# A change to a kernel

A Trainium2 kernel in raw Bass. Each change is traced through the code before it is run; then its result is given, and at the end why.

## The inputs

From the reference program:

~~~python
kernel_name = 'mk_hybrid_d1_jaxref_r8_7645d6'
~~~

The reference program's inputs, by name, type and shape:

~~~text
L0_attn_a_x: float32 [8, 256, 128]
L0_attn_a_Wq: float32 [128, 128]
L0_attn_a_Wk: float32 [128, 128]
L0_attn_a_Wv: float32 [128, 128]
L0_attn_a_Wo: float32 [128, 128]
L0_attn_b_qkv_w: float32 [384, 128]
L0_attn_b_qkv_b: float32 [384]
L0_attn_b_proj_w: float32 [128, 128]
L0_attn_b_proj_b: float32 [128]
L0_ffn_router_w: float32 [64, 128]
L0_ffn_e_bias: float32 [64]
L0_ffn_Wg: float32 [64, 128, 64]
L0_ffn_Wu: float32 [64, 128, 64]
L0_ffn_Wd: float32 [64, 64, 128]
L0_ffn_SWg: float32 [128, 128]
L0_ffn_SWu: float32 [128, 128]
L0_ffn_SWd: float32 [128, 128]
~~~

## The kernel

This version passes the check below. Parts that the changes do not touch are left out, as marked.

~~~python
from contextlib import ExitStack
import concourse.bass as bass
from concourse import mybir
F32 = mybir.dt.float32
F32R = mybir.dt.float32r
ALU = mybir.AluOpType
ACT = mybir.ActivationFunctionType
AX_X = mybir.AxisListType.X
P = 128
B, N = 8, 256
T = B * N
TILES = T // P
H, HD = 16, 8
E, I = 64, 64
PAIRS = E // 2
GROUPS = 4
GT = T // GROUPS
GTILES = GT // P
LT = 2 * GTILES
UNITS = H // 2
CHUNKS = H // 4
MT = N // P
UC = 2 * MT * N
VW = 32
VH = HD + 1
VB = H * VH + VW - VH + 1
R_MAX = 1e6
R_OVER = float(2 ** 20)
A_MOST = 1e12
BIG = float(2 ** 100)
# ... lines 31 to 37 stand in the diff
C_ID, C_HS, C_ROT, C_COS, C_SIN, C_END = 0, 128, 144, 272, 784, 1296
class Steps:
    def __init__(self, eng, sem):
        self.eng, self.sem, self.n = eng, sem, 0
    def do(self, ins):
        ins.then_inc(self.sem, 1)
        self.n += 1
    def sync(self):
        self.eng.wait_ge(self.sem, self.n)
def hybrid(nc, x, consts, wA, wB, bqk, brow, rwT, wexp, out):
    ctx = ExitStack()
    def sem(name):
        return ctx.enter_context(nc.semaphore(name))
    c_d = nc.dram_tensor("routing_coefficients", [E, T], F32, kind="Internal").ap()
    with ctx:
        def keep(name, shape, dt=F32):
            return ctx.enter_context(nc.sbuf_tensor(name, shape, dt))
        X = keep("X", [P, TILES, P])
        cst = keep("cst", [P, P])
        wa = keep("wa", [P, 4 * P])
        wo_b = keep("wo_b", [P, P])
        pb_s = keep("pb_s", [P, P])
        eb_s = keep("eb_s", [P, E])
        rw_s = keep("rw_s", [P, E])
# ... lines 62 to 68 left out
        sel = keep("sel", [P, 4, CHUNKS, 32], F32R)
# ... lines 70 to 72 left out
        ident = cst[:, 0:P]
        ps = ctx.enter_context(nc.psum_tensor("ps", [P, 8 * 512], F32))
        def bank(n, k=1):
            return ps[:, 512 * n:512 * (n + k)]
        with ExitStack() as att:
            def sb(name, shape, dt=F32):
                return att.enter_context(nc.sbuf_tensor(name, shape, dt))
            qt = sb("qt", [P, CHUNKS, T], F32R)
            kt = sb("kt", [P, CHUNKS, T], F32R)
            vt = sb("vt", [P, TILES, VB])
            with ExitStack() as att_a:
                def sa(name, shape, dt=F32):
                    return att_a.enter_context(nc.sbuf_tensor(name, shape, dt))
                gk = sa("gk", [P, CHUNKS, T], F32R)
                gq = sa("gq", [P, T], F32R)
                with ExitStack() as pre:
                    def sp_(name, shape, dt=F32):
                        return pre.enter_context(nc.sbuf_tensor(name, shape, dt))
# ... lines 91 to 110 left out
                XR, RR = 4, 5
                xr = sa("xr", [P, XR, 2 * UC])
                rr = sa("rr", [P, RR, 2 * UC])
                osb = sa("osb", [P, CHUNKS, N])
                rden = sa("rden", [P, MT, H])
                otok = sa("otok", [P, MT, P])
                oT = sa("oT", [P, N])
            with ExitStack() as att_b:
                def sb_(name, shape, dt=F32):
                    return att_b.enter_context(nc.sbuf_tensor(name, shape, dt))
                q2 = [sb_(f"q2{k}", [P, CHUNKS, N], F32R) for k in range(2)]
                mx = sb_("mx", [P, CHUNKS, 4, MT])
                mtok = sb_("mtok", [P, MT, P], F32R)
                mxT = sb_("mxT", [P, N], F32R)
                mxs = sb_("mxs", [P, CHUNKS, P], F32R)
                with ExitStack() as pre_b:
                    def pb_(name, shape, dt=F32):
                        return pre_b.enter_context(nc.sbuf_tensor(name, shape, dt))
# ... lines 129 to 147 left out
                wr = sb_("wr", [P, CHUNKS, 2 * UC])
                o_all = sb_("o_all", [P, CHUNKS, T])
# ... lines 150 to 152 left out
        with ExitStack() as ffn:
            def sb(name, shape, dt=F32):
                return ffn.enter_context(nc.sbuf_tensor(name, shape, dt))
# ... lines 156 to 163 left out
            with ExitStack() as rtr:
                def sr(name, shape, dt=F32):
                    return rtr.enter_context(nc.sbuf_tensor(name, shape, dt))
# ... lines 167 to 234 left out
        s_pv = sem("pv_in_psum")
# ... lines 236 to 252 left out
        s_s1 = sem("b_scores_in_psum")
        s_mx = sem("b_max_read")
        s_ms = sem("b_max_split_ready")
        s_mT = sem("b_maxT_in_psum")
        s_mr = sem("b_maxT_ready")
        s_mq = sem("b_max_rows_in_psum")
        s_q2 = sem("b_shifted_q_ready")
        s_s2 = sem("b_shifted_in_psum")
        s_e = sem("b_weights_ready")
        s_bpv = sem("b_pv_in_psum")
        s_bev = sem("b_pv_copied")
# ... lines 264 to 290 left out
        s_dve = sem("dve_steps")
# ... lines 292 to 301 left out
        def tok(s, m=0, n=N):
            return slice(s * N + m, s * N + m + n)
        def gtok(g):
            return slice(g * GT, (g + 1) * GT)
        @block.sync
        def _(sp):
            x_tiles = x.rearrange("b (m p) d -> p (b m) d", p=P)
            def load_x(g):
                tiles = slice(g * GTILES, (g + 1) * GTILES)
# ... lines 311 to 366 left out
            for c in range(FF_STEPS):
                sp.wait_ge(s_res, FF_STEPS + c + 1)
                tiles = slice(c * GTILES, (c + 1) * GTILES)
# ... lines 370 to 372 left out
        def _(pe):
            def mm(o, l, r, start=True, stop=True, **kw):
                return pe.matmul(o, l, r, start=start, stop=stop, **kw)
            def rows(j):
                return slice(32 * j, 32 * (j + 1))
            def project_a(g):
# ... lines 379 to 381 left out
                for t in range(GTILES):
                    last = pe.transpose(bank(0)[:, t * P:(t + 1) * P], xn[g % 2][:, t, :], ident)
# ... lines 384 to 391 left out
                mm(bank(1), wn[:, 0:P], xT[g % 2][:, :])
                mm(bank(2), wn[:, P:2 * P], xT[g % 2][:, :]).then_inc(s_qk, 1)
                for t in range(GTILES):
                    last = mm(bank(3)[:, t * P:(t + 1) * P], xT[g % 2][:, t * P:(t + 1) * P], wa[:, 2 * P:3 * P])
                last.then_inc(s_v, 1)
            def norms_a(g):
# ... lines 398 to 400 left out
                for k, sq in enumerate((sqq, sqk)):
                    for t in range(GTILES):
                        col = (k * GTILES + t) * H
                        last = mm(bank(0)[:, col:col + H], sq[:, t * P:(t + 1) * P], heads[:, :])
                last.then_inc(s_nrm, 1)
            def select_half(half, steps):
                for n, (table, src) in enumerate(steps):
                    for c in (2 * half, 2 * half + 1):
                        last = mm(bank(4 + c), table[rows(c), :, :].rearrange("p j r -> p (j r)"), src[rows(c), :],
                                  start=(n == 0), stop=(n == len(steps) - 1), tile_position=(32 * c, 0))
                last.then_inc((s_selL, s_selR)[half], 1)
            def select_a(g):
# ... lines 413 to 417 left out
                for k in range(2):
                    for t in range(GTILES):
                        last = pe.transpose(bank(4 + k)[:, t * P:(t + 1) * P],
                                            tab[g % 2][:, (k * GTILES + t) * H:(k * GTILES + t + 1) * H, :]
                                            .bitcast(F32).rearrange("p h r -> p (h r)"), ident)
# ... lines 423 to 438 left out
                for v in range(4):
                    if v == 2:
                        pe.wait_ge(s_outR, 3 * g + 2)
                    last = mm(bank(4 + v), gks[:, v * P:(v + 1) * P], tabT[1][:, :])
# ... lines 443 to 445 left out
                mm(bank(4), gqs[:, :], tabT[0][:, :]).then_inc(s_selL, 1)
            def prepare_a():
                project_a(0)
                norms_a(0)
                for g in range(GROUPS):
                    if g + 1 < GROUPS:
                        project_a(g + 1)
                        norms_a(g + 1)
                    select_a(g)
            def diff(U):
                s, c, j0 = U // UNITS, U % UNITS // 2, 2 * (U % 2)
                if U >= 1:
                    pe.wait_ge(s_N, U)
                for mt in range(MT):
                    for i in range(2):
                        last = mm(bank(i)[:, mt * N:(mt + 1) * N], kt[rows(j0 + i), c, tok(s, mt * P, P)],
                                  qt[rows(j0 + i), c, tok(s)], tile_position=(32 * (j0 + i), 0))
                last.then_inc(s_D, 1)
            def recip(U):
                s, c, j0 = U // UNITS, U % UNITS // 2, 2 * (U % 2)
                if U >= 1:
                    pe.wait_ge(s_X, U)
                for mt in range(MT):
                    for i in range(2):
# ... lines 470 to 481 stand in the diff
            def pv_a(s, c):
                C = CHUNKS * s + c
# ... lines 484 to 490 stand in the diff
                    pe.wait_ge(s_ores, s)
                for m in range(MT):
                    for c in range(CHUNKS):
                        last = pe.transpose(bank(6 + m)[:, c * P:(c + 1) * P], osb[:, c, m * P:(m + 1) * P], ident)
                last.then_inc(s_oP, 1)
            def o_transposed(s):
                pe.wait_ge(s_on, s + 1)
                for m in range(MT):
                    last = pe.transpose(bank(6)[:, m * P:(m + 1) * P], otok[:, m, :], ident)
                last.then_inc(s_oT, 1)
            def o_projected(s):
                pe.wait_ge(s_oTs, s + 1)
                for m in range(MT):
                    last = mm(bank(7)[:, m * P:(m + 1) * P], oT[:, m * P:(m + 1) * P], wa[:, 3 * P:4 * P])
                last.then_inc(s_wo, 1)
            def samples_a():
                diff(0)
                recip(0)
                for s in range(B + 2):
                    for u in range(UNITS):
                        U = s * UNITS + u
                        if U + 1 < B * UNITS:
                            diff(U + 1)
                            recip(U + 1)
                        if u % 2 == 0 and 0 <= 4 * s - 5 + u // 2 < CHUNKS * B:
                            C = 4 * s - 5 + u // 2
                            pv_a(C // CHUNKS, C % CHUNKS)
                        if 2 <= s:
                            if u == 3:
                                o_token_major(s - 2)
                            elif u == 5:
                                o_transposed(s - 2)
                            elif u == 7:
                                o_projected(s - 2)
            def rope_tables():
                pe.wait_ge(s_perm, 1)
                mm(bank(5), perm[:, 0, :], cstb[:, C_COS:C_COS + GT])
                mm(bank(6), perm[:, 0, :], cstb[:, C_SIN:C_SIN + GT])
                for r in range(2):
                    last = mm(bank(7)[:, 2 * r:2 * r + 2], perm[:, r, :], bqk_s[:, :])
                last.then_inc(s_nat, 1)
            def project_b(g):
# ... lines 533 to 536 left out
                for t in range(GTILES):
                    last = pe.transpose(bank(0)[:, t * P:(t + 1) * P], b_xn[g % 2][:, t, :], ident)
# ... lines 539 to 544 left out
                mm(bank(1), w2[:, 0, 0, :], b_xT[g % 2][:, :])
                mm(bank(2), w2[:, 0, 1, :], b_xT[g % 2][:, :]).then_inc(s_p1, 1)
                mm(bank(3), w2[:, 1, 0, :], b_xT[g % 2][:, :])
                mm(bank(0), w2[:, 1, 1, :], b_xT[g % 2][:, :]).then_inc(s_p2, 1)
                pe.wait_ge(s_u, 2 * g + 1)
                for t in range(GTILES):
                    last = mm(bank(1)[:, t * P:(t + 1) * P], b_xT[g % 2][:, t * P:(t + 1) * P], wb[:, 2 * P:3 * P])
                last.then_inc(s_v, 1)
            def select_b(g):
                pe.wait_ge(s_hi, GROUPS + g + 1)
                pe.wait_ge(s_lo, GROUPS + g + 1)
                q_steps = ((sel[:, S_QH], b_qh[g % 2]), (sel[:, S_QL], b_ql[g % 2]))
                k_steps = ((sel[:, S_KH], b_kh[g % 2]), (sel[:, S_KL], b_kl[g % 2]))
                L0, R0 = 4 * GROUPS + 2 * g, 3 * GROUPS + 2 * g
                pe.wait_ge(s_outL, L0)
                select_half(0, q_steps)
                pe.wait_ge(s_outR, R0)
                select_half(1, q_steps)
                pe.wait_ge(s_outL, L0 + 1)
                select_half(0, k_steps)
                pe.wait_ge(s_outR, R0 + 1)
                select_half(1, k_steps)
            def prepare_b():
                rope_tables()
                project_b(0)
                pe.wait_ge(s_natc, 2)
                for g in range(GROUPS):
# ... lines 572 to 631 stand in the diff
                        pe.wait_ge(s_on, B + 2 * c + 1)
                    elif c >= 2:
                        pe.wait_ge(s_on, B + 2 * c - 2)
                    for r in range(8):
                        last = pe.transpose(bank(4 * (c % 2) + r // 4)[:, r % 4 * P:(r % 4 + 1) * P],
                                            o_all[:, c, :].rearrange("p (l r) -> p r l", r=16)[:, 8 * half + r, :],
                                            ident)
                    last.then_inc(s_oP, 1)
                def projected(c):
                    pe.wait_ge(s_on, B + 2 * c + 2)
                    for j in range(4):
                        last = pe.transpose(bank(4 * (c % 2) + 2)[:, j * P:(j + 1) * P], b_otok[c % 2][:, j, :], ident)
                    last.then_inc(s_oT, 1)
                    pe.wait_ge(s_oTs, B + c + 1)
                    if c >= 2:
                        pe.wait_ge(s_ores, B + c - 1)
                    for j in range(4):
# ... lines 649 to 655 stand in the diff
                        projected(c - 1)
                    token_major(c, 1)
                projected(CHUNKS - 1)
            def logits(f, i):
                for g in range(2):
                    pe.wait_ge(s_fxn, lap(f, i, g))
                    for j in range(GTILES):
                        last = pe.transpose(bank(4 * g + 2)[:, j * P:(j + 1) * P], f_xn[g][:, j, :], ident)
                    last.then_inc(s_fxnT, 1)
                for g in range(2):
                    pe.wait_ge(s_fxT, lap(f, i, g))
                    pe.wait_ge(s_ch, lap(f, i, g) - 2 + CR_GRP)
                    for j in range(GTILES):
                        last = mm(bank(4 * g + 3)[:, j * E:(j + 1) * E], f_xT[g][:, j * P:(j + 1) * P], rw_s[:, :])
                    last.then_inc(s_lg, 1)
            def coefs_transposed(f, i):
                for g in range(2):
                    pe.wait_ge(s_cf, 2 * f + i + 1)
                    for j in range(GTILES):
                        last = pe.transpose(bank(4 * g + 3)[0:E, j * P:(j + 1) * P],
                                            coef[:, g * GTILES + j, :], ident)
                    last.then_inc(s_cT, 1)
            def prepare_f(f):
                if f == 0:
# ... lines 680 to 685 left out
                for c in range(FF_STEPS):
                    if c == 3:
                        pe.wait_ge(s_ch, lap(f, 1, 0) + CR_GRP)
                    mm(bank(c), zr[:, 0:P], zr[:, :], start=True, stop=False, skip_group_check=True)
            def experts(f):
                s0 = (PAIRS + 1) * FF_STEPS * f
                w0 = (PAIRS + 1) * f
                def y(n, slot, chunk):
                    pe.wait_ge(s_hl, n + CR_HL)
                    hi, lo = hh[chunk], hl[chunk]
                    for k, (l, r) in enumerate(((whi[slot], hi), (whi[slot], lo), (wlo[slot], hi))):
                        last = mm(bank(chunk), l[:, 2 * P:3 * P], r[:, :], start=False, stop=False,
                                  skip_group_check=True)
                    last.then_inc(s_yd, 1)
                def gate_up(n, slot, chunk, first):
                    cols = slice(chunk * FF_TOK, (chunk + 1) * FF_TOK)
                    hi, lo = whi[slot], wlo[slot]
                    for b, read, done in ((0, s_sg, s_g), (1, s_h1, s_u_)):
                        if not first:
                            pe.wait_ge(read, n - 1)
                        for k, (l, r) in enumerate(((hi, xh), (hi, xl), (lo, xh))):
                            last = mm(bank(4 + 2 * (chunk % 2) + b), l[:, b * P:(b + 1) * P], r[:, cols],
# ... lines 708 to 724 left out
                for c in range(FF_STEPS):
                    pe.wait_ge(s_yT, FF_STEPS * f + c + 1)
                    for j in range(GTILES):
                        last = pe.transpose(bank(4 + c)[:, j * P:(j + 1) * P],
                                            yT[:, (c * GTILES + j) * P:(c * GTILES + j + 1) * P], ident)
# ... lines 730 to 753 left out
        def _(act):
# ... lines 755 to 758 left out
            def project_a(g):
                act.wait_ge(s_xnT, g + 1)
                act.activation(xT[g % 2][:, :], bank(0), ACT.Copy).then_inc(s_xT, 1)
# ... lines 762 to 765 left out
                act.activation(sqk[:, :], bank(2), ACT.Square, scale=-0.5).then_inc(s_sq, 1)
                act.activation(qh[g % 2][:, :], bank(1), ACT.Copy)
                act.activation(kh[g % 2][:, :], bank(2), ACT.Copy).then_inc(s_hi, 1)
# ... lines 769 to 771 left out
                act.activation(vt[:, g * GTILES:(g + 1) * GTILES, 0:H * VH]
                               .rearrange("p t (h c) -> p t h c", c=VH)[:, :, :, 0:HD],
                               bank(3).rearrange("p (t h d) -> p t h d", t=GTILES, d=HD), ACT.Copy).then_inc(s_vc, 1)
            def select_a(g):
                act.wait_ge(s_tT, g + 1)
                act.activation(tabT[0][:, :], bank(4), ACT.Copy).then_inc(s_tq, 1)
                left = bank(4, 2).rearrange("p (c n) -> p c n", c=2)
                act.wait_ge(s_selL, 4 * g + 1)
                act.activation(qt[:, 0:2, gtok(g)], left, ACT.Identity, bias=qbias[:, 0:1]).then_inc(s_outL, 1)
                act.wait_ge(s_selL, 4 * g + 2)
                act.activation(kt[:, 0:2, gtok(g)], left, ACT.Identity, bias=kbias[:, 0:1]).then_inc(s_outL, 1)
                act.wait_ge(s_selL, 4 * g + 3)
                act.activation(gk[:, 0:2, gtok(g)], left, ACT.Copy).then_inc(s_outL, 1)
                act.wait_ge(s_selL, 4 * g + 4)
                act.activation(gq[:, gtok(g)], bank(4), ACT.Copy).then_inc(s_outL, 1)
# ... lines 787 to 796 left out
            def samples_a():
                def logs(C, scale, bias, power):
                    w = rr[:, C % RR, :]
                    act.wait_ge(s_S, C + 1)
                    if bias is None:
                        st.do(act.activation(w, w, ACT.Ln))
                    else:
                        st.do(act.activation(w, w, ACT.Ln, scale=scale, bias=bias))
                    st.sync()
                    act.activation(w, w, ACT.Exp, scale=power).then_inc(s_W, 1)
                for half in range(2 * B):
                    even, odd = 2 * half, 2 * half + 1
                    e, o = rr[:, even % RR, :], rr[:, odd % RR, :]
                    act.wait_ge(s_X, 2 * (even + 1))
                    if even >= RR:
                        act.wait_ge(s_pv, even - RR + 1)
                    act.activation(e, xr[:, even % XR, :], ACT.Sqrt, bias=one_c[:, 0:1])
                    act.activation(xr[:, even % XR, :], xr[:, even % XR, :], ACT.Sqrt).then_inc(s_R, 1)
                    act.wait_ge(s_P, half + 1)
                    act.activation(o, o, ACT.Sqrt).then_inc(s_R, 1)
                    act.preload_act_table_set("natural_log_exp_and_others")
                    if half >= 1:
                        logs(odd - 2, 2.0, one_c[:, 0:1], -1.0)
                    logs(even, 1.0, None, -2.0)
                logs(CHUNKS * B - 1, 2.0, one_c[:, 0:1], -1.0)
            def rope_tables():
                act.wait_ge(s_nat, 1)
                act.wait_ge(s_sgn, 1)
                act.activation(cos_s[:, :], bank(5), ACT.Copy)
                act.activation(sin_s[:, :], bank(6), ACT.Copy, scale=sgn[:, 0:1]).then_inc(s_natc, 1)
            def project_b(g):
                G = GROUPS + g
                act.wait_ge(s_xnT, G + 1)
                act.activation(b_xT[g % 2][:, :], bank(0), ACT.Copy).then_inc(s_xT, 1)
            def highs_b(g):
                for k, hi in enumerate((b_qh, b_kh)):
                    act.wait_ge(s_rope, 2 * g + k + 1)
                    last = act.activation(hi[g % 2][:, :], rope[k][:, :], ACT.Copy)
                last.then_inc(s_hi, 1)
            def select_b(g):
                left = bank(4, 2).rearrange("p (c n) -> p c n", c=2)
                act.wait_ge(s_selL, 4 * GROUPS + 2 * g + 1)
                act.activation(qt[:, 0:2, gtok(g)], left, ACT.Copy).then_inc(s_outL, 1)
                act.wait_ge(s_selL, 4 * GROUPS + 2 * g + 2)
                act.activation(kt[:, 0:2, gtok(g)], left, ACT.Identity, bias=kbias[:, 0:1]).then_inc(s_outL, 1)
            def prepare_b():
                for g in range(GROUPS):
                    norm_std(1, g)
                project_b(0)
                rope_tables()
                for g in range(GROUPS):
                    if g + 1 < GROUPS:
                        project_b(g + 1)
# ... lines 850 to 869 stand in the diff
                    act.activation(b_oT[c % 2][:, :], bank(4 * (c % 2) + 2), ACT.Copy).then_inc(s_oTs, 1)
            def f_norm_std(f, i):
                for g in range(2):
                    act.wait_ge(s_fstat, lap(f, i, g))
                    act.activation(std[g][:, :], mv[g][:, :, 1], ACT.Sqrt, bias=eps_s[:, 0:1]).then_inc(s_fstd, 1)
            def f_norm_copy(f, i):
                for g in range(2):
                    act.wait_ge(s_fxnT, lap(f, i, g))
                    act.activation(f_xT[g][:, :], bank(4 * g + 2), ACT.Copy).then_inc(s_fxT, 1)
                    act.activation(xh[:, group(i, g)], bank(4 * g + 2), ACT.Copy).then_inc(s_xh, 1)
            def scores(f, i):
                for g in range(2):
                    act.wait_ge(s_lg, lap(f, i, g))
                    act.activation(sc[:, g * GTILES:(g + 1) * GTILES, :].rearrange("p t e -> p (t e)"),
                                   bank(4 * g + 3)[:, 0:GTILES * E], ACT.Sigmoid).then_inc(s_sc, 1)
            def coef_copies(f, i):
                for g in range(2):
                    act.wait_ge(s_cT, lap(f, i, g))
                    act.wait_ge(s_cst[g], 16 * (2 * f + i) + CR_SCR)
                    act.activation(cT[g][:, :], bank(4 * g + 3)[0:E, :], ACT.Copy).then_inc(s_ch, 1)
            def prepare_f(f):
                f_norm_std(f, 0)
                f_norm_copy(f, 0)
                f_norm_std(f, 1)
                scores(f, 0)
                coef_copies(f, 0)
                f_norm_copy(f, 1)
                scores(f, 1)
                coef_copies(f, 1)
            def experts(f):
# ... lines 900 to 905 left out
                def high(n, c):
                    act.wait_ge(s_h, n + CR_H)
                    act.wait_ge(s_yd, n - FF_STEPS + CR_YD)
                    act.activation(hh[c][:, :], hf[c % 2][:, :], ACT.Copy).then_inc(s_hh, 1)
# ... lines 910 to 921 left out
                for c in range(FF_STEPS):
                    act.wait_ge(s_yd, end - (FF_STEPS - 1 - c) + CR_YD)
                    act.activation(yT[:, c * FF_TOK:(c + 1) * FF_TOK], bank(c), ACT.Copy).then_inc(s_yT, 1)
# ... lines 925 to 930 left out
            act.wait_ge(s_W, CHUNKS * B)
# ... lines 932 to 942 left out
            act.wait_ge(s_oTs, B + CHUNKS)
# ... lines 944 to 949 left out
        def _(pool):
# ... lines 951 to 954 left out
            def selectors():
# ... lines 956 to 960 left out
                of_q = ident.rearrange("p (c j r) -> p j c r", c=4, j=4)
# ... lines 962 to 969 left out
                of_k = ident.rearrange("p (c j r) -> p c j r", c=4, j=4)
# ... lines 971 to 993 left out
            def samples_a():
                for C in range(CHUNKS * B):
                    pool.wait_ge(s_R, C + 1)
                    pool.tensor_tensor(rr[:, C % RR, :], xr[:, C % XR, :], rr[:, C % RR, :], ALU.add).then_inc(s_S, 1)
            def prepare_b():
# ... lines 999 to 1001 left out
                pool.tensor_copy(natural(perm[:, 0, :]), stacked(ident)).then_inc(s_pool, 1)
# ... lines 1003 to 1014 left out
                pool.memset(mtok[:, :, :].rearrange("p t n -> p (t n)").bitcast(F32), 0.0)
                pool.memset(mxs[:, :, :].rearrange("p c n -> p (c n)").bitcast(F32), 0.0).then_inc(s_pool, 1)
                for g in range(GROUPS):
                    for k in range(2):
# ... lines 1019 to 1022 left out
                        pool.tensor_tensor(rope[k][:, :], u1[k][:, :], u2[k][:, :], ALU.add).then_inc(s_rope, 1)
                pool.wait_ge(s_pool, 4)
                to_m = mxs[:, :, :].rearrange("p c (j r) -> p c j r", r=32)[:, :, :, 24:26]
                of_m = ident.rearrange("p (j x) -> p j x", x=32)[:, :, 0:8].rearrange("p j (c e) -> p c j e", e=2)
                pool.tensor_copy(to_m, of_m).then_inc(s_sel, 1)
            def samples_b():
                xb = X[:, :, :]
                pool.tensor_tensor(xb, xb, pb_s[:, :].unsqueeze(1).broadcast_to([P, TILES, P]), ALU.add
# ... lines 1031 to 1057 left out
            pool.wait_ge(s_S, CHUNKS * B)
# ... lines 1059 to 1076 left out
        def _(dve):
# ... lines 1078 to 1093 left out
            def blocks():
                dve.wait_ge(s_id, 16)
                dve.tensor_reduce(blk[:, :, :], ident.rearrange("p (c j d) -> p j d c", c=4, j=4), AX_X, ALU.add)
                dve.tensor_reduce(heads[:, :], ident.rearrange("p (h d) -> p h d", d=HD), AX_X, ALU.add)
                ones = ident.rearrange("p (j r) -> p r j", r=32)
                st.do(dve.tensor_reduce(an[:, 0:4], ones[:, 24:28, :], AX_X, ALU.add))
                st.sync()
                dve.tensor_tensor(kbias[:, :], an[:, 0:1], an[:, 1:2], ALU.add)
                dve.tensor_tensor(qbias[:, :], an[:, 2:3], an[:, 3:4], ALU.add).then_inc(s_blk, 1)
# ... lines 1103 to 1106 left out
            def tables_a(g):
# ... lines 1108 to 1113 left out
                st.do(dve.tensor_scalar(an[:, :], nrm, -1.0, 1.0, ALU.mult, ALU.add))
# ... lines 1115 to 1133 left out
            def select_a(g):
# ... lines 1135 to 1138 left out
                dve.tensor_scalar(qt[:, 2:4, gtok(g)], right, qbias[:, 0:1], None, ALU.add).then_inc(s_outR, 1)
                dve.wait_ge(s_selR, 3 * g + 2)
                dve.tensor_scalar(kt[:, 2:4, gtok(g)], right, kbias[:, 0:1], None, ALU.add).then_inc(s_outR, 1)
# ... lines 1142 to 1167 left out
            def samples_a():
                def clamp(U):
                    C = U // 2
                    dve.wait_ge(s_D, U + 1)
                    if U % 2 == 0 and C >= XR:
                        dve.wait_ge(s_S, C - XR + 1)
                    at = slice(U % 2 * UC, (U % 2 + 1) * UC)
                    dve.tensor_scalar(xr[:, C % XR, at], bank(0, 2), 0.0, None, ALU.max).then_inc(s_N, 1)
                def ratio(U):
                    C = U // 2
                    at = slice(U % 2 * UC, (U % 2 + 1) * UC)
                    dve.wait_ge(s_G, U + 1)
                    dve.wait_ge(s_N, U + 1)
                    dve.scalar_tensor_tensor(xr[:, C % XR, at], bank(2, 2), R_MAX, xr[:, C % XR, at],
                                             ALU.min, ALU.mult).then_inc(s_X, 1)
                def product(C):
                    dve.wait_ge(s_X, 2 * C + 2)
                    if C >= RR:
                        dve.wait_ge(s_pv, C - RR + 1)
                    dve.scalar_tensor_tensor(rr[:, C % RR, :], xr[:, C % XR, :], 1.0, xr[:, C % XR, :],
                                             ALU.add, ALU.mult).then_inc(s_P, 1)
                def copy_out(s):
                    dve.wait_ge(s_pv, CHUNKS * (s + 1))
                    if s >= 1:
                        dve.wait_ge(s_oP, s)
                    dve.tensor_copy(osb[:, :, :], bank(4, 2).rearrange("p (c n) -> p c n", c=CHUNKS)).then_inc(s_ev, 1)
                def normalise(s):
                    dve.wait_ge(s_oP, s + 1)
                    raw = bank(6, 2).rearrange("p (m h x) -> p m h x", m=MT, x=32)
# ... lines 1197 to 1200 left out
                    dve.tensor_tensor(otok[:, :, :].rearrange("p m (h d) -> p m h d", d=HD), raw[:, :, :, 0:HD],
                                      rden[:, :, :].unsqueeze(3).broadcast_to([P, MT, H, HD]), ALU.mult
                                      ).then_inc(s_on, 1)
                def transposed(s):
# ... lines 1205 to 1207 left out
                    dve.tensor_copy(oT[:, :], bank(6)[:, 0:N]).then_inc(s_oTs, 1)
                def residual(s):
                    dve.wait_ge(s_wo, s + 1)
                    xg = X[:, MT * s:MT * (s + 1), :]
                    dve.tensor_tensor(xg, xg, bank(7)[:, 0:N].rearrange("p (m d) -> p m d", d=P), ALU.add
                                      ).then_inc(s_ores, 1)
                for s in range(B + 2):
                    for u in range(UNITS):
                        U = s * UNITS + u
                        if s < B:
# ... lines 1218 to 1220 left out
                        if u == 1 and s >= 2:
                            copy_out(s - 2)
# ... lines 1223 to 1226 left out
                        if s < B:
# ... lines 1228 to 1230 left out
                residual(B - 1)
            def prepare_b():
                def rope_parts(g):
                    for k in range(2):
# ... lines 1235 to 1237 left out
                        dve.scalar_tensor_tensor(u1[k][:, :], bank(1 + 2 * k), b2[:, 0, k:k + 1], cos_s[:, :],
                                                 ALU.add, ALU.mult)
                        dve.scalar_tensor_tensor(u2[k][:, :], bank((2, 0)[k]), b2[:, 1, k:k + 1], sin_s[:, :],
                                                 ALU.add, ALU.mult).then_inc(s_u, 1)
                def v_biased(g):
# ... lines 1243 to 1245 left out
                    dve.tensor_tensor(vt[:, g * GTILES:(g + 1) * GTILES, 0:H * VH]
# ... lines 1247 to 1249 left out
                                      .broadcast_to([P, GTILES, H, HD]), ALU.add).then_inc(s_vc, 1)
# ... lines 1251 to 1255 left out
                def select_b(g):
                    right = bank(6, 2).rearrange("p (c n) -> p c n", c=2)
                    dve.wait_ge(s_selR, 3 * GROUPS + 2 * g + 1)
                    dve.tensor_copy(qt[:, 2:4, gtok(g)], right).then_inc(s_outR, 1)
                    dve.wait_ge(s_selR, 3 * GROUPS + 2 * g + 2)
                    dve.tensor_scalar(kt[:, 2:4, gtok(g)], right, kbias[:, 0:1], None, ALU.add).then_inc(s_outR, 1)
# ... lines 1262 to 1265 left out
                first = ident.rearrange("p (h d) -> p h d", d=HD)[:, :, 0:HD // 2]
                by_head = mx[:, :, :, :].rearrange("p c j t -> p (c j t)")[:, 0:H]
                st.do(dve.tensor_reduce(by_head, first, AX_X, ALU.add))
                st.sync()
                norm_apply(0, b_xn[0], s_xn)
                norm_apply(1, b_xn[1], s_xn)
                st.do(dve.tensor_reduce(sgn[:, :], by_head, AX_X, ALU.add))
                st.sync()
                dve.tensor_scalar(sgn[:, :], sgn[:, :], -2.0, 1.0, ALU.mult, ALU.add).then_inc(s_sgn, 1)
                dve.wait_ge(s_nat, 1)
                st.do(dve.tensor_copy(b2[:, :, :], bank(7)[:, 0:4].rearrange("p (r k) -> p r k", k=2)))
                st.sync()
                dve.sem_inc(s_natc, 1)
                dve.wait_ge(s_bin, 16 * 4)
                dve.wait_ge(s_natc, 2)
                rope_parts(0)
                v_biased(0)
                for g in range(GROUPS):
                    if g + 2 < GROUPS:
                        dve.wait_ge(s_xnT, GROUPS + g + 1)
                        norm_apply(g + 2, b_xn[g % 2], s_xn)
                    lows_b(g)
                    if g + 1 < GROUPS:
                        rope_parts(g + 1)
                        v_biased(g + 1)
                    select_b(g)
            def samples_b():
                def head_max(U):
                    c, j0 = U % UNITS // 2, 2 * (U % 2)
# ... lines 1295 to 1301 stand in the diff
                    rows = mtok[:, :, :].rearrange("p t (j x) -> p t j x", x=32)[:, :, :, 0:8]
                    rows = rows.rearrange("p t j (c e) -> p t j c e", e=2)
                    whole = mx[:, :, :, :].rearrange("p c j t -> p t j c")
                    st.do(dve.tensor_scalar(rows[:, :, :, :, 0], whole, -1.0, None, ALU.mult))
                    st.sync()
                    for t in range(MT):
# ... lines 1308 to 1325 stand in the diff
                    dve.wait_ge(s_oP, B + n + 1)
                    raw = bank(4 * (c % 2), 2).rearrange("p (r j x) -> p r j x", r=8, x=32)
                    den = b_rden[c % 2][:, 8 * half:8 * half + 8, :]
                    st.do(dve.reciprocal(den, raw[:, :, :, HD]))
                    st.sync()
                    if c >= 2:
                        dve.wait_ge(s_oT, B + c - 1)
                    dve.tensor_tensor(b_otok[c % 2][:, :, :].rearrange("p j (r d) -> p r j d", d=HD)
                                      [:, 8 * half:8 * half + 8, :, :], raw[:, :, :, 0:HD],
                                      den.unsqueeze(3).broadcast_to([P, 8, 4, HD]), ALU.mult).then_inc(s_on, 1)
                def residual(c):
                    dve.wait_ge(s_wo, B + c + 1)
                    xg = X[:, 4 * c:4 * (c + 1), :]
                    dve.tensor_tensor(xg, xg, bank(4 * (c % 2) + 3).rearrange("p (t d) -> p t d", d=P), ALU.add
                                      ).then_inc(s_ores, 1)
                dve.wait_ge(s_pbx, 1)
                for c in range(CHUNKS):
                    normalise(c, 0)
                    if c >= 1:
                        residual(c - 1)
                    normalise(c, 1)
                residual(CHUNKS - 1)
            def route(f, i):
                def step(*instructions):
# ... lines 1350 to 1356 left out
                step(dve.tensor_tensor(sfc[:, :, :], sc[:, :, :],
                                       eb_s[:, :].unsqueeze(1).broadcast_to([P, LT, E]), ALU.add))
# ... lines 1359 to 1367 left out
                step(dve.tensor_tensor(gs[:, :, 0:8], top[2][:, :, :].rearrange("p (t k) e -> p t (k e)", k=8),
                                       second[2][:, :, :].rearrange("p (t k) e -> p t (k e)", k=8), ALU.add))
# ... lines 1370 to 1375 left out
                step(dve.tensor_scalar(mk[:, :, :], mk[:, :, :], 0.0, None, ALU.add))
# ... lines 1377 to 1379 left out
                step(dve.tensor_reduce(wsum[:, :], wsel[:, :, :], AX_X, ALU.add))
                step(dve.tensor_scalar(wsum[:, :], wsum[:, :], 1e-20, None, ALU.add))
# ... lines 1382 to 1409 left out
            def prepare_f(f):
                marks()
                if f == 0:
                    dve.wait_ge(s_ores, B)
                else:
                    dve.wait_ge(s_ores, B + CHUNKS)
# ... lines 1416 to 1423 left out
            def experts(f):
# ... lines 1425 to 1455 left out
                for c in range(FF_STEPS):
                    dve.wait_ge(s_yP, FF_STEPS * f + c + 1)
                    xg = X[:, c * GTILES:(c + 1) * GTILES, :]
                    dve.tensor_tensor(xg, xg, bank(4 + c).rearrange("p (t d) -> p t d", d=P),
                                      ALU.add).then_inc(s_res, 1)
# ... lines 1461 to 1468 left out
            dve.wait_ge(s_ores, B)
# ... lines 1470 to 1479 left out
            dve.wait_ge(s_ores, B + CHUNKS)
# ... lines 1481 to 1485 left out
def _feature_order():
    import numpy as np
    g, d, u = (a.ravel() for a in np.meshgrid(np.arange(2), np.arange(HD), np.arange(UNITS), indexing="ij"))
    head = 2 * u + g
    return head * HD + d, head, d
def _constants():
# ... lines 1492 to 1496 left out
    half = HD // 2
    for f in range(P):
        if d[f] < half:
            c[f + half * UNITS, C_ROT + f] = -1.0
        else:
            c[f - half * UNITS, C_ROT + f] = 1.0
    freq = (1.0 / 10000.0 ** (np.arange(0, HD, 2, dtype=np.float32) / HD)).astype(np.float32)
    pos = (np.arange(GT) % N).astype(np.float32)
    ang = (freq[d % half][:, None] * pos[None, :]).astype(np.float32)
# ... lines 1506 to 1543 left out
~~~

## The check

Each version is built for the chip and then run in the instruction-level simulator with its race detector on. The run must end, and the outputs must be finite and agree with the reference within bounds. A version can fail by a data race, a semaphore race, a deadlock, NaN or inf, wrong values, a read of memory that it has not written, or a refusal by the build. The simulator fills memory that was never written with NaN and refuses most reads of bytes that still belong to an earlier tile.

## Change 1, to the kernel above

~~~diff
--- before.py
+++ after.py
@@ -31,7 +31,7 @@
 FF_TOK = 512
 FF_STEPS = T // FF_TOK
 SCALE_B = HD ** -0.5
-AHEAD = UNITS + 3
+AHEAD = UNITS + 5
 CR_GRP, CR_SCR = 2, 16
 CR_WS, CR_HL, CR_H, CR_YD = 1, 2, 1, FF_STEPS
 ROUTE_SCALE = 2.5
@@ -470,12 +470,12 @@
                         last = mm(bank(2 + i)[:, mt * N:(mt + 1) * N], gk[rows(j0 + i), c, tok(s, mt * P, P)],
                                   gq[rows(j0 + i), tok(s)], tile_position=(32 * (j0 + i), 0))
                 last.then_inc(s_G, 1)
-            def pv(s, c, w, b0):
-                for mt in range(MT):
+            def pv(s, c, w, out, keys=range(MT)):
+                for mt in keys:
                     for j in range(4):
                         h = 4 * c + j
                         col = (j * MT + mt) * N
-                        last = mm(ps[rows(j), 512 * b0 + c * N:512 * b0 + (c + 1) * N],
+                        last = mm(out[rows(j), :],
                                   vt[:, MT * s + mt, h * VH:h * VH + VW], w[:, col:col + N],
                                   start=(mt == 0), stop=(mt == MT - 1), tile_position=(0, 32 * j))
                 return last
@@ -484,7 +484,7 @@
                 pe.wait_ge(s_W, C + 1)
                 if c == 0 and s >= 1:
                     pe.wait_ge(s_ev, s)
-                pv(s, c, rr[:, C % RR, :], 4).then_inc(s_pv, 1)
+                pv(s, c, rr[:, C % RR, :], bank(4, 2)[:, c * N:(c + 1) * N]).then_inc(s_pv, 1)
             def o_token_major(s):
                 pe.wait_ge(s_ev, s + 1)
                 if s >= 1:
@@ -572,60 +572,75 @@
                     if g + 1 < GROUPS:
                         project_b(g + 1)
                     select_b(g)
-            def b_scores(U):
+            def b_score_step(U, nt, i):
                 s, c, j0 = U // UNITS, U % UNITS // 2, 2 * (U % 2)
-                if U >= 1:
-                    pe.wait_ge(s_mx, U)
-                if U % UNITS == 0 and U >= UNITS:
-                    pe.wait_ge(s_q2, s)
+                return mm(bank(i)[:, nt * N:(nt + 1) * N], qt[rows(j0 + i), c, tok(s, nt * P, P)],
+                          kt[rows(j0 + i), c, tok(s)], tile_position=(32 * (j0 + i), 0))
+            def b_shifted_step(U, mt, i):
+                s, c, j0 = U // UNITS, U % UNITS // 2, 2 * (U % 2)
+                return mm(bank(2 + 2 * (U % 2) + i)[:, mt * N:(mt + 1) * N], kt[rows(j0 + i), c, tok(s, mt * P, P)],
+                          q2[s % 2][rows(j0 + i), c, :], tile_position=(32 * (j0 + i), 0))
+            def b_tiles(U, V):
+                shifted, scores = 0 <= U < B * UNITS, V < B * UNITS
+                if shifted and U % UNITS == 0:
+                    pe.wait_ge(s_q2, 2 * (U // UNITS) + 2)
+                if shifted and U >= 2:
+                    pe.wait_ge(s_e, U - 1)
+                if scores and V >= 1:
+                    pe.wait_ge(s_mx, V)
+                if shifted:
+                    mm(bank(2 + 2 * (U % 2)), mxs[:, 0, :], qt[:, 0, 0:2 * N])
+                for half in range(MT):
+                    if shifted:
+                        b_shifted_step(U, half, 0)
+                        last = b_shifted_step(U, half, 1)
+                        if half == MT - 1:
+                            last.then_inc(s_s2, 1)
+                    if scores:
+                        b_score_step(V, half, 0)
+                        last = b_score_step(V, half, 1)
+                        if half == MT - 1:
+                            last.then_inc(s_s1, 1)
+            def b_max_transposed(s):
+                pe.wait_ge(s_ms, s + 1)
+                if s >= 1:
+                    pe.wait_ge(s_q2, 2 * s)
                 for nt in range(MT):
-                    for i in range(2):
-                        last = mm(bank(i)[:, nt * N:(nt + 1) * N], qt[rows(j0 + i), c, tok(s, nt * P, P)],
-                                  kt[rows(j0 + i), c, tok(s)], tile_position=(32 * (j0 + i), 0))
-                last.then_inc(s_s1, 1)
-            def b_max_rows(s):
-                pe.wait_ge(s_ms, s + 1)
-                pe.wait_ge(s_mx, UNITS * (s + 1))
-                for nt in range(MT):
-                    last = pe.transpose(bank(0)[:, nt * P:(nt + 1) * P], mtok[:, nt, :].bitcast(F32), ident)
+                    last = pe.transpose(bank(7)[:, nt * P:(nt + 1) * P], mtok[:, nt, :].bitcast(F32), ident)
                 last.then_inc(s_mT, 1)
-                pe.wait_ge(s_mr, s + 1)
-                for c in range(CHUNKS):
-                    last = mm(bank(c // 2)[:, c % 2 * N:(c % 2 + 1) * N], mxs[:, c, :], mxT[:, :])
+            def b_max_selected(s, half):
+                if half == 0:
+                    pe.wait_ge(s_mr, s + 1)
+                else:
+                    pe.wait_ge(s_q2, 2 * s + 1)
+                for c in range(2):
+                    last = mm(bank(7)[:, c * N:(c + 1) * N], mxs[:, 2 * half + c, :], mxT[:, :])
                 last.then_inc(s_mq, 1)
-            def b_shifted(U):
-                s, c, j0 = U // UNITS, U % UNITS // 2, 2 * (U % 2)
-                if U % UNITS == 0:
-                    pe.wait_ge(s_q2, s + 1)
-                if U >= 2:
-                    pe.wait_ge(s_e, U - 1)
-                for mt in range(MT):
-                    for i in range(2):
-                        last = mm(bank(2 + 2 * (U % 2) + i)[:, mt * N:(mt + 1) * N],
-                                  kt[rows(j0 + i), c, tok(s, mt * P, P)], q2[s % 2][rows(j0 + i), c, :],
-                                  tile_position=(32 * (j0 + i), 0))
-                last.then_inc(s_s2, 1)
-            def pv_b(s, c):
-                C = CHUNKS * s + c
+            def b_max_step(V):
+                s, at = (V - UNITS) // UNITS, (V - UNITS) % UNITS
+                if V >= UNITS and at == 0:
+                    b_max_transposed(s)
+                elif V >= UNITS and at in (1, 2):
+                    b_max_selected(s, at - 1)
+            def pv_b(C, half):
+                s, c = C // CHUNKS, C % CHUNKS
                 pe.wait_ge(s_e, 2 * (C + 1))
-                if c == 0 and s >= 1:
-                    pe.wait_ge(s_bev, s)
-                pv(s, c, wr[:, C % CHUNKS, :], 6).then_inc(s_bpv, 1)
+                if C % 2 == 0 and half == 0 and C >= 2:
+                    pe.wait_ge(s_bev, C // 2)
+                last = pv(s, c, wr[:, C % CHUNKS, :], bank(6)[:, c % 2 * N:(c % 2 + 1) * N], (half,))
+                if half == MT - 1:
+                    last.then_inc(s_bpv, 1)
             def samples_b():
-                for U in range(AHEAD):
-                    b_scores(U)
-                    if U == UNITS - 1:
-                        b_max_rows(0)
-                for U in range(B * UNITS):
-                    b_shifted(U)
+                for V in range(AHEAD):
+                    b_tiles(-1, V)
+                    b_max_step(V)
+                for U in range(B * UNITS + 3):
                     V = U + AHEAD
-                    if V < B * UNITS:
-                        b_scores(V)
-                        if V % UNITS == UNITS - 1:
-                            b_max_rows(V // UNITS)
-                    if U % 2 == 1 and U >= 3:
-                        pv_b((U - 3) // UNITS, (U - 3) % UNITS // 2)
-                pv_b(B - 1, CHUNKS - 1)
+                    b_tiles(U, V)
+                    if U >= 3:
+                        pv_b((U - 3) // 2, (U - 3) % 2)
+                    if V < (B + 1) * UNITS:
+                        b_max_step(V)
             def o_of_b():
                 def token_major(c, half):
                     if half == 1:
@@ -649,7 +664,7 @@
                         last = mm(bank(4 * (c % 2) + 3)[:, j * P:(j + 1) * P], b_oT[c % 2][:, j * P:(j + 1) * P],
                                   wo_b[:, :])
                     last.then_inc(s_wo, 1)
-                pe.wait_ge(s_bev, B)
+                pe.wait_ge(s_bev, 2 * B)
                 for c in range(CHUNKS):
                     token_major(c, 0)
                     if c >= 1:
@@ -850,20 +865,21 @@
                     highs_b(g)
                     select_b(g)
             def samples_b():
-                def copy_out(s):
-                    act.wait_ge(s_bpv, CHUNKS * (s + 1))
-                    act.activation(o_all[:, :, tok(s)], bank(6, 2).rearrange("p (c n) -> p c n", c=CHUNKS), ACT.Copy
+                def copy_out(n):
+                    s, c = n // 2, n % 2 * 2
+                    act.wait_ge(s_bpv, 2 * (n + 1))
+                    act.activation(o_all[:, c:c + 2, tok(s)], bank(6).rearrange("p (c n) -> p c n", c=2), ACT.Copy
                                    ).then_inc(s_bev, 1)
-                for U in range(B * UNITS):
+                for U in range(B * UNITS + 3):
                     C = U // 2
-                    act.wait_ge(s_s2, U + 1)
-                    if C >= CHUNKS:
-                        act.wait_ge(s_bpv, C - CHUNKS + 1)
-                    act.activation(wr[:, C % CHUNKS, U % 2 * UC:(U % 2 + 1) * UC], bank(2 + 2 * (U % 2), 2), ACT.Exp,
-                                   scale=SCALE_B).then_inc(s_e, 1)
-                    if U >= UNITS and U % UNITS == 2:
-                        copy_out(U // UNITS - 1)
-                copy_out(B - 1)
+                    if U < B * UNITS:
+                        act.wait_ge(s_s2, U + 1)
+                        if C >= CHUNKS:
+                            act.wait_ge(s_bpv, C - CHUNKS + 1)
+                        act.activation(wr[:, C % CHUNKS, U % 2 * UC:(U % 2 + 1) * UC], bank(2 + 2 * (U % 2), 2), ACT.Exp,
+                                       scale=SCALE_B).then_inc(s_e, 1)
+                    if U >= 6 and U % 4 == 2:
+                        copy_out((U - 6) // 4)
             def o_of_b():
                 for c in range(CHUNKS):
                     act.wait_ge(s_oT, B + c + 1)
@@ -1295,7 +1311,7 @@
                     dve.wait_ge(s_s1, U + 1)
                     dve.tensor_reduce(mx[:, c, j0:j0 + 2, :], bank(0, 2).rearrange("p (i t m) -> p i t m", i=2, t=MT),
                                       AX_X, ALU.max).then_inc(s_mx, 1)
-                def max_rows(s):
+                def max_split(s):
                     dve.wait_ge(s_mx, UNITS * (s + 1))
                     if s >= 1:
                         dve.wait_ge(s_mT, s)
@@ -1308,18 +1324,31 @@
                         last = dve.scalar_tensor_tensor(rows[:, t, :, :, 1], whole[:, t], -1.0, rows[:, t, :, :, 0],
                                                         ALU.mult, ALU.subtract)
                     last.then_inc(s_ms, 1)
+                def max_rows(s):
                     dve.wait_ge(s_mT, s + 1)
-                    dve.tensor_copy(mxT[:, :], bank(0)[:, 0:N]).then_inc(s_mr, 1)
-                    dve.wait_ge(s_mq, s + 1)
+                    if s >= 1:
+                        dve.wait_ge(s_mq, 2 * s)
+                    dve.tensor_copy(mxT[:, :], bank(7)[:, 0:N]).then_inc(s_mr, 1)
+                def shift(s, half):
+                    dve.wait_ge(s_mq, 2 * s + half + 1)
                     if s >= 2:
                         dve.wait_ge(s_s2, UNITS * (s - 1))
-                    dve.tensor_tensor(q2[s % 2][:, :, :], bank(0, 2).rearrange("p (c n) -> p c n", c=CHUNKS),
-                                      qt[:, :, tok(s)], ALU.add).then_inc(s_q2, 1)
+                    cs = slice(2 * half, 2 * half + 2)
+                    dve.tensor_tensor(q2[s % 2][:, cs, :], bank(7).rearrange("p (c n) -> p c n", c=2),
+                                      qt[:, cs, tok(s)], ALU.add).then_inc(s_q2, 1)
                 dve.wait_ge(s_sel, 3)
-                for U in range(B * UNITS):
-                    head_max(U)
-                    if U % UNITS == UNITS - 1:
-                        max_rows(U // UNITS)
+                for V in range((B + 1) * UNITS):
+                    if UNITS <= V < B * UNITS and V % UNITS == 0:
+                        dve.wait_ge(s_ms, V // UNITS)
+                    if V < B * UNITS:
+                        head_max(V)
+                    s, at = V // UNITS - 1, V % UNITS
+                    if at == UNITS - 1 and V < B * UNITS:
+                        max_split(s + 1)
+                    elif at == 0 and s >= 0:
+                        max_rows(s)
+                    elif at in (1, 2) and s >= 0:
+                        shift(s, at - 1)
             def o_of_b():
                 def normalise(c, half):
                     n = 2 * c + half
~~~

### Trace

1. Hunks in order.
- `AHEAD` goes from 11 to 13.
- `pv` takes `out` and `keys`. `pv_a` passes `bank(4, 2)[:, c*N:(c+1)*N]`.
- PE `samples_b` is rebuilt. Scores use banks 0-1, shifted scores banks 2-5, maxima bank 7 (formerly 0-1), PV bank 6 (formerly 6-7). An untiled matmul on `mxs`, `qt` is added into bank 2 or 4. Semaphores: s_q2, s_e, s_mx, s_s1, s_s2, s_ms, s_mT, s_mr, s_mq, s_bev, s_bpv.
- `o_of_b` waits for `s_bev` 2*B.
- ACT `copy_out(n)` handles two chunks from bank 6, and its loop runs 67 trips.
- DVE: `max_rows` splits into `max_split`, `max_rows` and `shift`; s_mq and s_q2 now count two per sample.

2. `pv_a`: columns of `bank(4, 2)` from c*N equal the old 512*4 + c*N. The default `keys` gives the same mt order. Same addresses, same flags.

3. Scores. Trip V waits `s_mx` >= V, so head_max(V-1) has read banks 0-1. DVE waits `s_s1` >= V+1. V=0 needs no wait on this semaphore. Could the previous phase still read bank 1? `v_biased(3)` precedes DVE's `select_b(2)`, whose outR count PE awaits in `select_b(3)` (`R0`). Closed.

4. `mx` WAR: head_max(8) overwrites what max_split(0) reads. Before it stands `dve.wait_ge(s_ms, V // UNITS)` with value 1, and the same at 16 through 56. At V=64 nothing is written. `mtok` is rewritten by max_split(s) after `s_mT` >= s, so the transposes of s-1 are complete.

5. Bank 7 and `mxT`, sample 0:
- PE at V=8 issues score 8, then waits s_ms 1 (DVE produced it at V=7) and transposes.
- DVE at V=8 runs head_max(8), waits s_mT 1, copies, s_mr=1.
- PE at V=9 waits s_mx 9, then s_mr 1, writes both halves of bank 7, s_mq=1.
- DVE at V=9 runs head_max(9), waits s_mq 1, adds, s_q2=1.
- PE at V=10 waits s_q2 1 and writes the second pair, s_mq=2. DVE ends with s_q2=2.

For sample 1, transposes wait s_q2 2 and the `mxT` copy waits s_mq 2. Every overwrite has its reader's wait. Last sample: PE V=64,65,66 are U=51,52,53, below the `(B + 1) * UNITS` limit; DVE runs V to 71. Counts end at s_mT 8, s_mq 16, s_q2 16.

6. Who read bank 7 before sample 0? DVE's `select_b(3)` reads it, with its result increment before head_max on the same engine, and s_ms comes after DVE's later waited work. DVE is strict FIFO, so that read precedes the transposes. Rope's earlier use of bank 7 was read at `b2`, before s_natc 2.

7. Deadlock at the shifted start? U=8s waits `s_q2` 2s+2, with V=8s+13. The last shift of sample s is fed by PE at V=8s+10, issued earlier. For s=0 the prologue reaches V=12. DVE's shift(s) for s>=2 waits s_s2 8(s-1). PE at V=8s+9 has U=8s-4 and has already issued far more. No cycle. That wait also protects `q2[s % 2]` from readers of sample s-2.

8. Shifted banks. U waits `s_e` >= U-1, so exp(U-2) has read the pair 2-3 or 4-5. U=0 takes bank 2, U=1 bank 4. Is bank 4 free of ACT's last `select_b` read at U=1? Any wait between the preparation and the samples would be in the left-out driver lines; the printed lines do not decide it. The access at U=1 has the same position relative to ACT's work as before, except that more scores precede it.

9. The added `mm(bank(2 + 2 * (U % 2)), mxs[:, 0, :], qt[:, 0, 0:2 * N])`.
- Shapes: stationary 128x128, moving 128x512, output 512 fp32, exactly one bank. Both operands are F32R in SBUF.
- `mxs` was zeroed whole, then filled before the s_sel that DVE awaits; PE reaches the line only after s_q2 2.
- `qt` group 0 columns were written on all partitions by both selects; group 1-3 waits in PE's `select_b` cover them.
- The result is thrown away: steps mt=0 and mt=1 with i=0 write columns 0-255 and 256-511 on all 128 partitions with start=True. Nothing stale is added.

10. Is there a row-tile conflict between that matmul and the next 32-row tile in the same bank? The Trainium skill's PSUM page forbids two different row tiles in one bank at once. The first occupies every row group, so the follower needs a row group the first is using, and its TensorE page states matmuls start and complete in order. The two are not independent side-by-side tiles. The page does not measure a full tile followed by a small one, so this stays a small doubt. Between shifted U and score V, j0 differs (13 is odd), but banks 2-5 and 0-1 differ too. Inside one bank the same rows are used by each step, and U+2 keeps U's rows.

11. Split PV accumulation. U=3: C=0, half 0, start=True, stop=False on four quadrants of bank 6. U=4: C=0, half 1, start=False. Is anything issued between with first_mm into bank 6? `b_tiles` touches 0-5, `b_max_step` touches 7. No. U=5 opens C=1 in columns 256-511; first_mm clears bits of the bank's quadrants, yet C=0 is complete and its data stays. Sound.

12. Bank 6 reuse. U=7: C=2 half 0 waits `s_bev` 1. ACT at U=6 runs exp(6), then copy_out(0) waits s_bpv 2, met by PE's U=6 (C=1, half 1). Before that PE needs s_e 4 only. A middle trip: U=35, C=16 waits s_bev 8, produced by copy_out(7) at ACT U=34. Last: PE U=66 is C=31 half 1, s_bpv=32; ACT U=66 is copy_out(15), s_bev=16. Index check: n=15 gives s=7, c=2, matching C=30,31.

13. `wr` slots: exp(U) with C>=4 waits s_bpv C-3. At U=8, C=4 waits 1, given by PE's U=4. PE U=8 is issued independently after s_e 7. No loop; both halves have read the slot.

14. `o_of_b` waits 16, so ACT has finished banks 2-6 and DVE's reads of 0, 1, 7 precede s_q2 16, which PE awaited at U=56. Whether a left-out line on another engine waits on `s_bev` or `s_q2` cannot be seen; such a wait would now pass earlier.

15. Weighing: counts, slots and bank reuse close from prologue to tail. The riskiest new access is the throwaway untiled matmul into bank 2 or 4; it is closed by `pe.wait_ge(s_e, U - 1)` for the reader and by the full overwrite in `b_shifted_step`. Remaining doubt lies with unseen waits and full-to-row-tile succession. The forecast is a pass.

Verdict before the run: it passes the check (chance of passing: 84 in 100).

### Result

The version passed the check.

## Why change 1 passed

A near version failed with a data race:

~~~text
RaceCondition: Single-core race (core 0)
WRITE(mx) without proper synchronization with prior op READ(mx) which is DVE instruction #973, but this WRITE is only synchronized with DVE instructions through #972.
Prior Instruction I-5962 : DVE TensorScalarPtr wait:S[dve_steps]>=150 out=[dt.float32r@mtok_set+1:[[256, 128], [32, 4], [2, 4]]] in=[dt.float32@mx_set:[[32, 128], [2, 4], [8, 4]], -1, dt.float32r@mtok_set:[[256, 128], [32, 4], [2, 4]]] op0=AluOpType.mult reverse0=False op1=AluOpType.subtract reverse1=False apply_transpose=False is_tensor_scalar_addr=False is_scalar_tensor_tensor=True is_tensor_tensor_scan=False negate_second_output=False 
[cut]
~~~

From that version to this one:

~~~diff
--- before.py
+++ after.py
@@ -640,5 +640,5 @@
                     if U >= 3:
                         pv_b((U - 3) // 2, (U - 3) % 2)
-                    if V < (B + 1) * UNITS + 3:
+                    if V < (B + 1) * UNITS:
                         b_max_step(V)
             def o_of_b():
@@ -1339,4 +1339,6 @@
                 dve.wait_ge(s_sel, 3)
                 for V in range((B + 1) * UNITS):
+                    if UNITS <= V < B * UNITS and V % UNITS == 0:
+                        dve.wait_ge(s_ms, V // UNITS)
                     if V < B * UNITS:
                         head_max(V)
~~~

The easiest place to break is `mx`. The two `scalar_tensor_tensor` instructions of `max_split` read it, and the last is followed only by `.then_inc(s_ms, 1)`. The next DVE access is `head_max` of the following sample, whose `tensor_reduce` rewrites `mx`. Its wait on `s_s1` gives no order against that read: PE's score step waits on `s_mx`, not on `s_ms`. In the previous order `max_rows` waited for `s_mT`, which PE raised only after `s_ms`, before the next sample's `head_max`. The split moves that wait behind `head_max`.

`dve.wait_ge(s_ms, V // UNITS)` restores the order with values 1 to 7 at V = 8, 16, ..., 56. The near version lacks it. The message shows the consequence: a WRITE of `mx` synchronized only through DVE #972, against the READ by #973, printed as I-5962, a multiply and subtract from `mx_set` into `mtok_set`. Its output offset of 1 and its wait on `dve_steps` make it the t=0 instruction of the two. The writer is not printed; it is likely `head_max`. The rule that issue order on DVE does not suffice here comes from the message.

The first hunk removes another problem. With `+ 3`, V = 72 would make PE wait for `s_ms` 9, while only eight increments exist: a hang by the code, though the message shown for the near version reports only the race.

Elsewhere the waits balance: `s_q2` reaches 16, `s_bev` 16, `s_bpv` 32, and bank 7 is rewritten only after its reader.

On a chip. No chip run of this version is shown, and a pass in the simulator leaves that open.

The trace in hindsight. The forecast was right. Step 4 decided it: it named the overwrite of `mx` by head_max(8) and the `s_ms` wait that orders it. Step 15 instead ranked the throwaway matmul as riskiest.

Step 12 is false in "PE needs s_e 4 only": before that PV step, `b_tiles` at U=6 waits for `s_e` 5. ACT has done exp(5) by then, so no cycle follows.

Step 10 is false in "Inside one bank the same rows are used by each step" for banks 0 and 1: score V=0 uses `rows(0)` in bank 0 and V=1 uses `rows(2)`; the `s_mx` wait separates them.

Steps 8 and 14 left unseen waits open; the pass settles them for the checker. The full-to-row-tile doubt of step 10 is settled for the simulator only.

To carry over. When a combined step is split and its later part moves behind the next producer, list the waits that move with it, and check that each buffer the earlier part still reads is covered by a wait or an explicit drain before the next write, even on the same Vector queue.
